# A change to a kernel

A Trainium2 kernel in raw Bass. Each change is traced through the code before it is run; then its result is given, and at the end why.

## The inputs

The reference program's inputs, by name, type and shape:

~~~text
x: float32 [8, 128, 128]
ctx_768: float32 [8, 128, 96]
mask_BxS_bf1: bool [8, 128]
mask_BxS2_bf1: bool [8, 128]
mask_BxS2_bk0: bool [8, 128]
L0_attn_Wq: float32 [128, 1024]
L0_attn_Wk: float32 [128, 1024]
L0_attn_Wv: float32 [128, 1024]
L0_attn_Wo: float32 [1024, 128]
L0_xattn_Wq: float32 [128, 512]
L0_xattn_Wk: float32 [96, 512]
L0_xattn_Wv: float32 [96, 512]
L0_xattn_Wout: float32 [512, 128]
L0_xattn_bout: float32 [128]
L0_ffn_router_w: float32 [8, 128]
L0_ffn_w1: float32 [8, 128, 512]
L0_ffn_b1: float32 [8, 512]
L0_ffn_w2: float32 [8, 512, 128]
L0_ffn_b2: float32 [8, 128]
L1_attn_Wq: float32 [16, 128, 64]
L1_attn_Wk: float32 [16, 128, 64]
L1_attn_Wv: float32 [16, 128, 64]
L1_attn_proj_w: float32 [128, 1024]
L1_attn_proj_b: float32 [128]
L1_xattn_Wq: float32 [128, 128]
L1_xattn_Wk: float32 [96, 128]
L1_xattn_Wv: float32 [96, 128]
L1_xattn_W_film_in: float32 [128, 256]
L1_xattn_b_film_in: float32 [256]
L1_xattn_W_film_out: float32 [128, 256]
L1_xattn_b_film_out: float32 [256]
L1_xattn_g_norm_in: float32 [128]
L1_xattn_b_norm_in: float32 [128]
L1_xattn_g_norm_out: float32 [128]
L1_xattn_b_norm_out: float32 [128]
L1_xattn_g_ffn: float32 [128]
L1_xattn_b_ffn: float32 [128]
L1_xattn_W1: float32 [128, 512]
L1_xattn_b1: float32 [512]
L1_xattn_W2: float32 [512, 128]
L1_xattn_b2: float32 [128]
L1_xattn_log_dt: float32 [128]
L1_xattn_A_re: float32 [128, 64]
L1_xattn_A_im: float32 [128, 64]
L1_xattn_C_re: float32 [128, 64]
L1_xattn_C_im: float32 [128, 64]
L1_xattn_D_skip: float32 [128]
L1_xattn_mod_gate: float32 []
L1_ffn_wqkv: float32 [2, 128, 1536]
L1_ffn_q_scale: float32 [2, 64]
L1_ffn_k_scale: float32 [2, 64]
L1_ffn_wo: float32 [2, 512, 128]
L1_ffn_ln_g: float32 [2, 128]
L1_ffn_ln_b: float32 [2, 128]
L1_ffn_w1: float32 [2, 128, 682]
L1_ffn_b1: float32 [2, 682]
L1_ffn_w2: float32 [2, 341, 128]
L1_ffn_b2: float32 [2, 128]
L2_attn_Wq: float32 [128, 128]
L2_attn_bq: float32 [128]
L2_attn_Wk: float32 [128, 128]
L2_attn_bk: float32 [128]
L2_attn_Wv: float32 [128, 128]
L2_attn_bv: float32 [128]
L2_attn_Wo: float32 [128, 128]
L2_attn_bo: float32 [128]
L2_attn_rel_k_emb: float32 [257, 8]
L2_attn_rel_v_emb: float32 [257, 8]
L2_xattn_Wq: float32 [128, 128]
L2_xattn_Wk: float32 [96, 128]
L2_xattn_Wv: float32 [96, 128]
L2_xattn_Wo: float32 [128, 128]
L2_ffn_gate_w: float32 [128, 8]
L2_ffn_w1: float32 [8, 128, 512]
L2_ffn_w2: float32 [8, 512, 128]
L3_attn_Wq_down: float32 [128, 1024]
L3_attn_Wk_down: float32 [128, 1024]
L3_attn_Wv_down: float32 [128, 1024]
L3_attn_Wq_up_c: float32 [64, 4]
L3_attn_Wq_up_e: float32 [64, 4]
L3_attn_Wk_up_c: float32 [64, 4]
L3_attn_Wk_up_e: float32 [64, 4]
L3_attn_Wv_up: float32 [64, 8]
L3_attn_Wc: float32 [128, 128]
L3_xattn_ln_x_g: float32 [96]
L3_xattn_ln_x_b: float32 [96]
L3_xattn_ln_l_g: float32 [128]
L3_xattn_ln_l_b: float32 [128]
L3_xattn_qn_g: float32 [64]
L3_xattn_kn_g: float32 [64]
L3_xattn_Wq: float32 [128, 128]
L3_xattn_Wkv: float32 [256, 96]
L3_xattn_Wlkv: float32 [256, 128]
L3_xattn_Wo: float32 [128, 128]
L3_xattn_bo: float32 [128]
L3_ffn_w_g: float32 [128, 8]
L3_ffn_c_fc: float32 [8, 128, 512]
L3_ffn_c_proj: float32 [8, 512, 128]
~~~

## The kernel

This version passes the check below. Parts that the changes do not touch are left out, as marked.

~~~python
import itertools
from contextlib import ExitStack
import numpy as np
import concourse.bass as bass
from concourse import mybir
LAYERS = (0, 1, 2, 3, 4, 5, 6, 7, 8, 9, 10, 11)
ALU = mybir.AluOpType
ACT = mybir.ActivationFunctionType
F32 = mybir.dt.float32
BF16 = mybir.dt.bfloat16
AX_X = mybir.AxisListType.X
ds = bass.ds
P = 128
B = 8
PAIRS = B // 2
D = 128
CTX = 96
BANK = 512
# ... lines 19 to 21 left out
    def __init__(self, sem, names, base=0):
        self.sem, self.names, self.now, self.base = sem, list(names), 0, base
        self.last_turn, self.left_out = None, []
        assert len(set(self.names)) == len(self.names)
    def leave_out(self, turn, names):
        self.last_turn, self.left_out = turn, [n for n in names if n in self.names]
    def turn(self):
        return len(self.names)
# ... lines 30 to 42 left out
    def at(self, name, it=0):
        place = self.names.index(name)
        if isinstance(it, int) and it == self.last_turn:
            place -= sum(n in self.left_out for n in self.names[:place])
        return (it + 1) * len(self.names) + (self.base + place + 1)
class Core:
    def __init__(self, nc, ctx):
        self.nc, self.ctx, self.counts = nc, ctx, {}
        self.ln_sem = {n: self.sem(f"ln_{n}") for n in ("dve", "pool", "pe", "act")}
        self.ln_passed = dict.fromkeys(self.ln_sem, 0)
    def sbuf(self, name, shape, dt=F32):
        return self.ctx.enter_context(self.nc.sbuf_tensor(name, shape, dt))
    def sem(self, name):
        return self.ctx.enter_context(self.nc.semaphore(name))
    def marks(self, name, names):
        return Marks(self.sem(name), names)
    def count(self, name):
        if name not in self.counts:
            self.counts[name] = Count(self.sem(name))
        self.counts[name].base = self.counts[name].raised
        return self.counts[name]
    def loop_marks(self, name, names, loops):
        count = self.count(name)
# ... lines 66 to 74 left out
    def load_table(self, func):
        self.nc.scalar.activation(self.unused[:, :], self.ones[:, 0:1], func)
# ... lines 77 to 81 left out
    def __init__(self, tensor):
        self.tensor, self.at = tensor, 0
    def take(self, *shape):
        n = int(np.prod(shape))
        ap = self.tensor[:, self.at:self.at + n]
        self.at += n
        assert self.at <= self.tensor.shape[1], self.at
        if len(shape) == 2:
            ap = ap.rearrange("p (a b) -> p a b", a=shape[0])
        if len(shape) == 3:
            ap = ap.rearrange("p (a b c) -> p a b c", a=shape[0], b=shape[1])
        return ap
def for_heads(bias, n=4):
    return bias.unsqueeze(1).broadcast_to([bias.shape[0], n, bias.shape[1]])
def layer_l0_xattn(core, tag, w):
    nc, ps, norm = core.nc, core.ps, NormInBlock(core)
    H, K = 8, 64
    CH = H * K // P
# ... lines 100 to 105 left out
    shift, prob = c.take(2, BANK), c.take(H, P)
# ... lines 107 to 110 left out
    half = lambda h: slice(h * BANK, h * BANK + BANK)
    (ones_set, x_out, biased, filled, emptied, scores, tops, shifted, turned, exped, valued, inverse, normed, added) = (
        core.count(n) for n in (
            "ones_set", "x_out", "x_biased", "bank_filled", "bank_emptied", "attn_scores", "attn_tops", "attn_shifted",
            "attn_turned", "attn_exped", "attn_valued", "attn_inverse", "attn_normed", "attn_added"))
    TURNS = range(-1, B + 2)
    first = [("k", 0, i) for i in range(CH)] + [("v", 0), ("q", 0, 0), ("q", 0, 1)]
# ... lines 118 to 126 left out
    with nc.Block(tag, no_gpsimd_drain=True) as block:
# ... lines 128 to 288 left out
class Count:
    def __init__(self, sem):
        self.sem, self.raised, self.base = sem, 0, 0
    def up(self, by=1):
        self.raised += by
        return by
    def at(self, n, by=1):
        return self.base + (n + 1) * by
class NormInBlock:
    EVENTS = ("stats", "aggr", "eps", "rstd", "xn", "turned")
    def __init__(self, core, src=None, out=None, earlier=None):
        self.core, self.nc = core, core.nc
        self.src, self.out = core.x if src is None else src, core.xn if out is None else out
        self.halves = 0 if earlier is None else earlier.halves + 2
        counts = [core.count(f"norm_{n}") for n in self.EVENTS] if earlier is None else earlier.counts
        self.counts = counts
        self.stats, self.aggr, self.eps, self.rstd, self.xn, self.turned = counts
    def batch(self, count, b):
        return count.at(self.halves * (B // 2) + b)
    def half(self, count, h):
        return count.at(self.halves + h)
    def dve_stats(self, dve, h):
        nc, core, half = self.nc, self.core, B // 2
# ... lines 312 to 321 left out
        core, half = self.core, B // 2
# ... lines 323 to 327 left out
    def dve(self, dve):
        for h in range(2):
            self.dve_stats(dve, h)
        for h in range(2):
            self.dve_xn(dve, h)
    def pool(self, pool, h):
        core, half = self.core, B // 2
        pool.wait_ge(self.eps.sem, self.half(self.eps, h))
        rows = slice(half * h, half * h + half)
        self.nc.gpsimd.tensor_tensor(core.ln_rstd[:, rows], core.ln_ve[:, rows], core.ln_half[:, rows], ALU.pow) \
            .then_inc(self.rstd.sem, self.rstd.up())
    def pe(self, pe, h, bank):
        for b in range(B // 2 * h, B // 2 * (h + 1)):
            pe.wait_ge(self.xn.sem, self.batch(self.xn, b))
            t = self.nc.tensor.transpose(self.core.ps[bank][:, b % 4 * P:(b % 4 + 1) * P], self.out[:, b, :],
                                         self.core.ident[:, :])
        t.then_inc(self.turned.sem, self.turned.up())
class SmallHeads:
    STEPS = 2 * B
    EVENTS = ("scores", "tops", "shifted", "turned", "exped", "valued", "outs", "back", "inverse", "normed",
              "turned_out", "outT", "projected", "added")
    def __init__(self, core, c, wo, more=None, o=None):
        self.core, self.nc, self.wo = core, core.nc, wo
# ... lines 351 to 356 left out
        self.prob = self.take_prob(c)
# ... lines 358 to 488 left out
    def act(self, act, scale):
        for p in range(self.STEPS + 3):
            if p < self.STEPS:
                self.act_exp(act, p, scale)
            if p % 2 == 0 and 0 <= (p - 4) // 2 < B:
                self.act_outT(act, (p - 4) // 2, 7)
            if p % 2 == 0 and 0 <= (p - 2) // 2 < B:
                self.act_outs(act, (p - 2) // 2)
def layer_l2_xattn(core, tag, w):
    nc, ps, norm = core.nc, core.ps, NormInBlock(core)
# ... lines 499 to 502 left out
    ones_set, keys_made, values_made, keys_out, keys_read, keys_out1, values_out, x_out, queries_made, queries_out = (
        core.count(n) for n in ("ones_set", "keys_made", "values_made", "keys_out", "keys_read",
                                                "keys_out1", "values_out", "x_out", "queries_made", "queries_out"))
    half = lambda h: slice(h * BANK, h * BANK + BANK)
    made = lambda bank: ps[bank][:, :].rearrange("p (b h d) -> p b h d", b=4, h=16)
    with nc.Block(tag, no_gpsimd_drain=True) as block:
        @block.gpsimd
        def _(pool):
            nc.gpsimd.memset(sm.vaug[:, :, :, 8:9], 1.0).then_inc(ones_set.sem, ones_set.up())
            for h in range(2):
                norm.pool(pool, h)
            pool.wait_ge(keys_read.sem, keys_read.at(0))
            for i in range(4):
                nc.gpsimd.tensor_scalar(sm.km[:, i, half(1)], keys, of_four[:, i:i + 1], None, ALU.mult) \
                    .then_inc(keys_out1.sem, keys_out1.up())
# ... lines 518 to 576 left out
def layer_l3_attn(core, tag, w):
    nc, ps, norm = core.nc, core.ps, NormInBlock(core)
    c = Carve(core.scratch)
    down = [w.take(8, P) for _ in range(3)]
# ... lines 581 to 586 left out
    (ones_set, eff_made, eff_out, x_out, made, rotated, k_summed, q_summed, keys_out, values_made, values_out) = (
        core.count(n) for n in ("ones_set", "eff_made", "eff_out", "x_out", "made", "rotated",
                                                "k_summed", "q_summed", "keys_out", "values_made", "values_out"))
    half = lambda h: slice(h * BANK, h * BANK + BANK)
    ORDER = (("k", eff_k[:, 0, :]), ("ks", eff_k[:, 1, :]), ("q", eff_q[:, 0, :]), ("qs", eff_q[:, 1, :]))
    with nc.Block(tag, no_gpsimd_drain=True) as block:
# ... lines 593 to 683 left out
class Link:
    def __init__(self, eng, chain):
        self.eng, self.chain, self.n = eng, chain, 0
    def __call__(self, *instructions):
        for ins in instructions:
            ins.then_inc(self.chain.sem, self.chain.up())
            self.n += 1
        self.eng.wait_ge(self.chain.sem, self.chain.at(self.n - 1))
def unit(m, name, n, it, units):
    return m.at(f"{name}{n % units}", it if n >= 0 else it - 1)
class Route:
    BANK_OF_SCORES = 7
    def __init__(self, core, tag, c, w):
        self.core, self.nc, self.tag = core, core.nc, tag
        self.wr, self.tri = w.take(8), w.take(P)
        self.gates, self.val, self.prob = c.take(8, B), c.take(B, 8), c.take(B, 8)
        self.spare, self.top, self.col, self.total = c.take(B, 16), c.take(B, 8), c.take(B), c.take(B)
        self.picks, self.before = [c.take(B, 8) for _ in range(2)], [c.take(B, 8) for _ in range(2)]
        self.chain, self.scored, self.shifted, self.exped, self.picked, self.counted, self.done = (
            core.count(f"route_{n}") for n in ("chain", "logits", "shifted", "exp", "picks", "counts", "by_token"))
    def scores(self, n=0):
        at = 64 * n
        return self.core.ps[self.BANK_OF_SCORES][:, at:at + 64]
    def by_batch(self, ap):
        return ap.rearrange("p (b e) -> p b e", e=8)
    def pe(self, pe):
        for b in range(B):
            mm = self.nc.tensor.matmul(self.scores()[:, b * 8:(b + 1) * 8], self.core.xnT[:, b * P:(b + 1) * P], self.wr,
                                       start=True, stop=True)
        mm.then_inc(self.scored.sem, self.scored.up())
    def pe_counts(self, pe):
        pass
    def act(self, act):
        act.wait_ge(self.shifted.sem, self.shifted.at(0))
        self.nc.scalar.activation(self.prob, self.prob, ACT.Exp).then_inc(self.exped.sem, self.exped.up())
    def dve_shift(self, dve, link):
        nc, scores = self.nc, self.by_batch(self.scores())
# ... lines 721 to 724 left out
    def dve(self, dve):
        nc, prob, pick = self.nc, self.prob, self.picks[0]
        link = Link(dve, self.chain)
        self.dve_shift(dve, link)
        dve.wait_ge(self.exped.sem, self.exped.at(0))
        link(nc.vector.tensor_reduce(self.col, prob, AX_X, ALU.add))
        link(nc.vector.reciprocal(self.col, self.col))
        link(nc.vector.tensor_tensor(prob, prob, over_experts(self.col), ALU.mult))
        pick_top(nc, link, prob, self.spare, self.top, pick, 2, -1.0)
        link(nc.vector.tensor_tensor(pick, pick, prob, ALU.mult))
        link(nc.vector.tensor_tensor(self.total, self.top[:, :, 0], self.top[:, :, 1], ALU.add))
# ... lines 736 to 744 stand in the diff
            self.nc.tensor.matmul(self.scores(k), self.tri, self.picks[k].rearrange("p b e -> p (b e)"),
                                  start=True, stop=False)
            mm = self.nc.tensor.matmul(self.scores(k), self.core.ones[:, :],
# ... lines 748 to 765 stand in the diff
            link(nc.vector.tensor_tensor(before[0][:, b, :], before[0][:, b - 1, :], first[:, b - 1, :], ALU.add))
        link(nc.vector.tensor_tensor(before[1][:, 0, :], before[0][:, B - 1, :], first[:, B - 1, :], ALU.add))
        for b in range(1, B):
            v = nc.vector.tensor_tensor(before[1][:, b, :], before[1][:, b - 1, :], second[:, b - 1, :], ALU.add)
# ... lines 770 to 782 stand in the diff
    E, HC = 8, 4
    UNITS, COUNTS_AT, ASIDE_AT = 2 * E, 2, 4
    UP_BANKS, Y_BANKS = (0, 1, 2, 3), (4, 5, 6)
    wa, wb = [c.take(HC * P) for _ in range(2)], [c.take(HC, D) for _ in range(2)]
    hT = [c.take(HC, BANK) for _ in range(2)]
    half = lambda h: slice(h * BANK, h * BANK + BANK)
    x_out, up_made, up_out, down_made, added = (core.count(n) for n in (
        "x_out", "expert_up", "expert_act", "expert_down", "expert_added"))
    loads = [core.count(f"expert_weights{s}") for s in range(2)]
    with nc.Block(tag, no_gpsimd_drain=True) as block:
        @block.sync
        def _(sp):
            for e in range(E):
                if e >= 2:
                    sp.wait_ge(down_made.sem, down_made.at(2 * (e - 2) + 1))
                load = loads[e % 2]
                sp.dma_start(wa[e % 2], w1[e]).then_inc(load.sem, load.up(16))
                sp.dma_start(wb[e % 2].rearrange("p c d -> p (c d)"), w2[e]).then_inc(load.sem, load.up(16))
        @block.gpsimd
        def _(pool):
            for h in range(2):
                norm.pool(pool, h)
            if other is not None:
                pool.wait_ge(norm.xn.sem, norm.batch(norm.xn, B - 1))
                for h in range(2):
                    other.pool(pool, h)
        @block.tensor
        def _(pe):
            def up(u):
                e, h = u // 2, u % 2
                if h == 0:
                    pe.wait_ge(loads[e % 2].sem, loads[e % 2].at(e // 2, 32))
                for i in range(HC):
                    if u > 0:
                        pe.wait_ge(up_out.sem, up_out.at((u - 1) * HC + i))
                    nc.tensor.matmul(ps[UP_BANKS[i]][:, :], wa[e % 2][:, i * P:(i + 1) * P], core.xnT[:, half(h)],
                                     start=True, stop=True).then_inc(up_made.sem, up_made.up())
            def down(u):
                e, h = u // 2, u % 2
                pe.wait_ge(up_out.sem, up_out.at(u * HC + HC - 1))
                if u >= 3:
                    pe.wait_ge(added.sem, added.at(u - 3))
                for t in range(4):
                    for i in range(HC):
                        mm = nc.tensor.matmul(ps[Y_BANKS[u % 3]][:, t * P:(t + 1) * P], hT[h][:, i, t * P:(t + 1) * P],
# ... lines 828 to 856 left out
        def _(dve):
# ... lines 858 to 863 left out
            for u in range(UNITS):
# ... lines 865 to 867 left out
                if u >= 2:
                    dve.wait_ge(added.sem, added.at(u - 2))
# ... lines 870 to 874 left out
                v.then_inc(added.sem, added.up())
def pe_logits(core, pe, tag, wr, done):
    pe.wait_ge(*core.w_loaded[tag])
    for b in range(B):
        mm = core.nc.tensor.matmul(core.ps[0][:, b * 8:(b + 1) * 8], core.xnT[:, b * P:(b + 1) * P], wr,
                                   start=True, stop=True)
    mm.then_inc(done.sem, done.up())
def over_experts(col):
    return col.unsqueeze(2).broadcast_to([P, B, 8])
def dve_softmax(core, dve, link, prob, col, logits_done, shifted, exp_done, done):
# ... lines 885 to 888 left out
    nc.vector.tensor_tensor(prob, logits, over_experts(col), ALU.subtract).then_inc(shifted.sem, shifted.up())
# ... lines 890 to 892 left out
    nc.vector.tensor_tensor(prob, prob, over_experts(col), ALU.mult).then_inc(done.sem, done.up())
    dve.wait_ge(done.sem, done.at(0))
# ... lines 895 to 899 left out
    link(m)
    link(nc.vector.memset(top[:, :, k:8], low))
    for b in range(B):
        m = nc.vector.match_replace(spare[:, b, :], top[:, b, :], spare[:, b, :], low)
    link(m)
    link(nc.vector.tensor_tensor(out, values, spare[:, :, 0:8], ALU.not_equal))
def layer_l2_ffn(core, tag, w, w1, w2):
    c = Carve(core.scratch)
# ... lines 908 to 915 stand in the diff
    CAP = int(P * 2.0 / E) + 1
    N = B * CAP
    PARTS = ((0, 3), (3, 6), (6, 8))
    c = Carve(core.scratch)
    wr, b1, b2, tri, order = w.take(E), w.take(E, HC), w.take(E), w.take(P), w.take(CAP)
    placed, scored = w.take(B, E, CAP), w.take(B, E, CAP)
    given = [w.take(B, P)[0:CAP * (last - first)] for first, last in PARTS]
    wa, wb = c.take(E, HC * P), c.take(E, HC, D)
    taken, yT = c.take(E, B, CAP), c.take(B, E, CAP)
    hT = [c.take(HC, N) for _ in range(2)]
    y = c.take(B, D)
    prob, col, mask, place = c.take(B, E), c.take(B), c.take(B, E), c.take(B, E)
    own, left, top = c.take(P)[0:64, :], c.take(P)[0:64, :], c.take(8)[0:64, :]
    UP_BANKS, DOWN_BANKS, TURN_BANK, OUT_BANKS = (0, 1, 2), (3, 4), 5, (6, 7)
    half = lambda h: slice(h * BANK, h * BANK + BANK)
    flat = lambda ap: ap.rearrange("p a b -> p (a b)")
    (chain, logits_done, shifted, exp_done, ready, turned, chosen, back, masked, counted, x_out, weights_loaded, found,
     weighed, gathered, copied, up, gelu, down, down_out, filled, emptied, spread, added) = (
        core.count(n) for n in (
            "route_chain", "route_logits", "route_shifted", "route_exp", "route_by_token", "route_by_expert",
            "route_chosen", "route_gates", "route_picks", "route_counts", "x_out", "rows_loaded", "attn_tops",
            "attn_shifted", "attn_scores", "qk_out", "attn_projected", "attn_exped", "attn_valued", "attn_outs",
            "bank_filled", "bank_emptied", "attn_turned", "attn_added"))
    turns = [("given", k, h) for k in range(3) for h in range(2)] + [("out", k, h) for k in range(3) for h in range(2)]
    at = {1: {0: turns[0], 1: turns[1]}, 2: {0: turns[2], 1: turns[3]}, 3: {0: turns[4], 1: turns[5]},
          5: {0: turns[6], 1: turns[7]}, 7: {0: turns[8], 1: turns[9]}, 9: {0: turns[10], 1: turns[11]}}
    spread_at = {6: 0, 8: 1, 10: 2}
    with nc.Block(tag, no_gpsimd_drain=True) as block:
        @block.sync
        def _(sp):
            for n in range(2):
                four = slice(4 * n, 4 * n + 4)
                sp.dma_start(wa[:, four, :], w1[four].rearrange("e p f -> p e f")) \
                    .then_inc(weights_loaded.sem, weights_loaded.up(16))
                sp.dma_start(wb[:, four].rearrange("p e c d -> p e (c d)"), w2[four].rearrange("e p f -> p e f")) \
                    .then_inc(weights_loaded.sem, weights_loaded.up(16))
        @block.gpsimd
        def _(pool):
            for h in range(2):
                norm.pool(pool, h)
            pool.wait_ge(weighed.sem, weighed.at(3))
            conv_kernels(core, pool, 2)
        @block.tensor
        def _(pe):
# ... lines 960 to 981 left out
            def turn(task):
                kind, k, h = task
# ... lines 984 to 986 left out
                first, last = PARTS[k]
# ... lines 988 to 1047 left out
        def _(dve):
# ... lines 1049 to 1067 left out
            spots = [a.rearrange("p b e c -> p (b e) c") for a in (placed, scored)]
# ... lines 1069 to 1078 left out
            def empty(task):
                kind, k, h = task
# ... lines 1081 to 1102 left out
def layer_l0_attn(core, tag, w):
    nc, ps, norm = core.nc, core.ps, NormInBlock(core)
    CH, K = 8, 64
    c = Carve(core.scratch)
    wqT, wo, wk, wvT = w.take(CH, P), w.take(CH, D), w.take(CH * P), w.take(CH, P)
    both = c.take(2 * CH, D)
    ek, ekT, us, gg, mm = c.take(CH, P), c.take(CH * P), c.take(CH * P), c.take(CH, D), c.take(D)
    top, tot, inv = c.take(2, CH), c.take(2, CH), c.take(2, CH)
    K_BANKS, T_BANKS, U_BANKS, G_BANKS = (0, 1), (2, 3), (4, 5), (6, 7)
    half = lambda h: slice(h * BANK, h * BANK + BANK)
# ... lines 1113 to 1115 left out
     sums_act, heads_made, inverse, scaled, joined, joined_out, projected, added) = (
        core.count(n) for n in (
            "x_out", "keys_out1", "keys_out", "keys_made", "attn_tops", "attn_exped", "attn_turned", "qk_out",
            "exped_left", "queries_made", "queries_out", "attn_shifted", "attn_scores", "attn_inverse", "attn_normed",
            "attn_valued", "attn_outs", "attn_projected", "attn_added"))
    with nc.Block(tag, no_gpsimd_drain=True) as block:
        @block.gpsimd
        def _(pool):
            for h in range(2):
                norm.pool(pool, h)
            conv_kernels(core, pool, 0)
# ... lines 1127 to 1265 left out
def layer_l1_attn(core, tag, w):
    nc, ps, norm = core.nc, core.ps, NormInBlock(core)
    H, K, UNITS, STEPS = 16, 64, B // 2, 2 * B
# ... lines 1269 to 1275 left out
    shift, prob = c.take(2, BANK), c.take(8, P)
# ... lines 1277 to 1280 left out
    tokens = lambda ap: ap.rearrange("p (b t) -> p b t", b=2)
    rows = lambda n: slice(K * n, K * n + K)
    half = lambda h: slice(h * BANK, h * BANK + BANK)
    (ones_set, x_out, filled, emptied, stored, loaded0, loaded1, scores, tops, shifted, turned, exped, valued, inverse,
     normed, added) = (
        core.count(n) for n in (
            "ones_set", "x_out", "bank_filled", "bank_emptied", "v_stored", "v_loaded0", "v_loaded1",
            "attn_scores", "attn_tops", "attn_shifted", "attn_turned", "attn_exped", "attn_valued", "attn_inverse",
            "attn_normed", "attn_added"))
# ... lines 1290 to 1302 left out
    with nc.Block(tag, no_gpsimd_drain=True) as block:
# ... lines 1304 to 1329 left out
        def _(pe):
# ... lines 1331 to 1336 left out
            def project(u, m):
# ... lines 1338 to 1342 left out
                else:
                    weight, first = (wq, 4 * (m - 4)) if m < 8 else (wk, 4 * (m - 8))
# ... lines 1345 to 1353 left out
            for n in TURNS:
# ... lines 1355 to 1363 left out
                if 0 <= n + 1 < STEPS:
                    u, first = (n + 1) // 4, (n + 1) % 4 * 4
# ... lines 1366 to 1494 left out
    def __init__(self, core, out):
        super().__init__(core, out=out)
        self.first, self.chained = core.count("norm_first"), core.count("chained")
    def pool(self, pool, h):
        core, tt, rows = self.core, self.nc.gpsimd.tensor_tensor, slice(B // 2 * h, B // 2 * (h + 1))
# ... lines 1500 to 1502 left out
        link = Link(pool, self.chained)
# ... lines 1504 to 1509 left out
def layer_l3_xattn(core, tag, w):
    nc, ps = core.nc, core.ps
    H, K, STEPS = 2, 64, B // 2
# ... lines 1513 to 1521 left out
    shift, prob = c.take(2, BANK), c.take(8, P).rearrange("p (h n) t -> p h n t", h=2)
# ... lines 1523 to 1997 left out
def layer_l1_ffn(core, tag, w):
    nc, ps = core.nc, core.ps
    DEPTH, HID, H, K, HF = 2, 341, 8, 64, D // 2
    WIDTHS = [P, P, HID - 2 * P]
    CHUNKS = len(WIDTHS)
# ... lines 2003 to 2005 left out
    GATED_BANKS, DOWN_BANK = (((0, 1), (2, 3), (0, 1)), ((2, 3), (6, 7), (2, 3))), (5, 1)
# ... lines 2007 to 2207 left out
            def down(d, h):
                pe.wait_ge(gated.sem, gated.at(chunk_at(d, h, CHUNKS - 1)))
                for t in range(4):
                    for i, m in enumerate(WIDTHS):
                        mm = nc.tensor.matmul(ps[DOWN_BANK[h]][:, t * P:(t + 1) * P], hT[h][0:m, i, t * P:(t + 1) * P],
                                              w2[d][0:m, i, :], start=(i == 0), stop=(i == CHUNKS - 1))
                mm.then_inc(down_made.sem, down_made.up())
# ... lines 2215 to 2391 left out
            def add(d, g):
                dve.wait_ge(projected.sem, projected.at(g))
                if d > 0:
                    dve.wait_ge(joined.sem, joined.at(2 * (d - 1) + g % 8 // 4))
                nc.vector.tensor_tensor(res[:, g % 8, :], res[:, g % 8, :], ps[O_BANKS[1]][:, Y_AT:Y_AT + D], ALU.add) \
                    .then_inc(added.sem, added.up())
# ... lines 2398 to 2492 left out
SSM = 64
TAPS = 16
SEGMENTS = P // TAPS
# ... lines 2496 to 2527 left out
def conv_kernels(core, pool, part):
    nc, s = core.nc, core.ssm
    N, R, S = SSM, TAPS, SEGMENTS
# ... lines 2531 to 2534 left out
    wa = c.take(S, 2 * N)
# ... lines 2536 to 2582 left out
class StateSpace:
    def __init__(self, core):
# ... lines 2585 to 2594 left out
def top_attention(core, tag, c, spare, toe, wq, wk, wv, film, film_bias, gate, g_in, b_in, u, scale_out, shift_out):
    nc, ps, norm = core.nc, core.ps, NormInBlock(core)
    H, K, TOP = 4, 32, 32
# ... lines 2598 to 2621 left out
        def _(sp):
            sp.dma_start(core.conv_dram.ap(), core.conv_kp).then_inc(taps.sem, 16)
            sp.wait_ge(taps.sem, taps.base + 16)
            CHN = 16
            for n in range(D // CHN):
                src = bass.AP(tensor=core.conv_dram.ap().tensor, offset=n * CHN * 2 * P,
                              ap=[[1, P], [2 * P, CHN], [1, P]])
                sp.dma_start(toe[:, n * CHN:(n + 1) * CHN, :], src).then_inc(rows.sem, 16)
# ... lines 2630 to 2836 left out
def state_space_out(core, tag, c, toe, u, scale_out, shift_out, w1, w2, b1, b2, gf, bf, g_out, b_out):
    nc, ps = core.nc, core.ps
    GROUPS, HC = D // 16, 4
    mid = NormInBlock(core, c.take(B, D), core.xn)
    y = mid.src
    last = NormInBlock(core, u, core.xn, earlier=mid)
    turns = c.take(2 * 4, P)
    hT = [toe[:, 16 * n:16 * n + 16, :].rearrange("p (i a) t -> p i (a t)", i=HC) for n in range(2)]
# ... lines 2845 to 2851 left out
    with nc.Block(tag, no_gpsimd_drain=True) as block:
# ... lines 2853 to 2922 left out
        def _(dve):
# ... lines 2924 to 2938 left out
            for h in range(2):
# ... lines 2940 to 2942 left out
                nc.vector.tensor_tensor(part, part, ps[4 + h][:, :], ALU.add).then_inc(summed.sem, summed.up())
                dve.wait_ge(summed.sem, summed.at(h))
# ... lines 2945 to 2947 left out
                dve.wait_ge(last.xn.sem, last.batch(last.xn, B // 2 * h + B // 2 - 1))
# ... lines 2949 to 2951 left out
                nc.vector.tensor_tensor(core.x[:, in_half(h), :], core.x[:, in_half(h), :], part, ALU.add) \
                    .then_inc(added.sem, added.up())
def layer_l1_xattn(core, tag, w):
# ... lines 2955 to 2957 left out
    w1, w2, b1, b2, gf, bf = w.take(4 * P), w.take(4, D), w.take(4), w.take(D), w.take(1), w.take(1)
# ... lines 2959 to 2965 left out
def wide(*parts):
    out = []
    for a in parts:
        a = np.asarray(a)
        a = a.reshape(a.shape[0], -1)
        out.append(np.pad(a, ((0, P - a.shape[0]), (0, 0))))
    return np.ascontiguousarray(np.concatenate(out, 1))
def rows(a):
    a = np.asarray(a)
    return a.reshape(-1, P, a.shape[-1]).transpose(1, 0, 2).reshape(P, -1)
def lay_weights(i):
    g = {k: np.asarray(v) for k, v in i.items()}
    every = lambda a: np.broadcast_to(a[None], (P, a.shape[0]))
    lay = {}
    lay["l0_xattn"] = wide(g["L0_xattn_Wq"], g["L0_xattn_Wk"], g["L0_xattn_Wv"],
                           rows(g["L0_xattn_Wout"]), every(g["L0_xattn_bout"]))
    of_four = (np.arange(P)[:, None] % 32 // 8 == np.arange(4)[None, :]).astype(np.float32)
# ... lines 2983 to 2989 stand in the diff
    heads = lambda a: a.transpose(1, 0, 2).reshape(D, 16 * 64)
    proj = g["L1_attn_proj_w"].T.reshape(16, 64, D).transpose(1, 0, 2)
    lay["l1_attn"] = wide(*[heads(g[f"L1_attn_W{n}"]) for n in "qkv"], np.concatenate([proj, proj]),
                          g["L1_attn_proj_b"][:, None])
    twice = lambda a: np.concatenate([a, a])[:, None]
    lkv = g["L3_xattn_Wlkv"].T
    lay["l3_xattn"] = wide(g["L3_xattn_Wq"].T, lkv, g["L3_xattn_Wkv"].T, g["L3_xattn_Wo"].T, every(g["L3_xattn_bo"]),
                           *[g[f"L3_xattn_ln_{n}"][:, None] for n in ("x_g", "x_b", "l_g", "l_b")],
                           twice(g["L3_xattn_qn_g"]), twice(g["L3_xattn_kn_g"]))
    parts = [*xpos_tables(), np.eye(P, k=1, dtype=np.float32)]
# ... lines 3000 to 3019 left out
    placed = np.where(of_four > 0, g[n + "bq"][:, None], 0).astype(np.float32)
# ... lines 3021 to 3060 left out
def build(nc, x_in, ctx_in, ctxk_in, masks_in, text_in, ssm_in, out, weights, experts):
    names = [LAYER_NAMES[n] for n in LAYERS]
    with ExitStack() as ctx:
# ... lines 3064 to 3078 left out
        core.scratch = core.sbuf("scratch", [P, SCRATCH])
        wbuf = [core.sbuf(f"weights{n}", [P, WEIGHTS]) for n in range(2)]
        core.conv_kp = core.sbuf("conv_kernels_sb", [P, 2 * P])[:, :]
        core.ssm = StateSpace(core)
        core.unused = core.sbuf("unused", [P, 1])
        core.ln_half = core.sbuf("ln_half", [P, B])
        core.ident_bf, core.causal_bf = core.sbuf("ident_bf", [P, P], BF16), core.sbuf("causal_bf", [P, P], BF16)
        core.band_bf = core.sbuf("band_bf", [P, P], BF16)
        core.ones_bf = core.sbuf("ones_bf", [P, P], BF16)
        core.key_bias, core.lat_key_bias = core.sbuf("key_bias", [P, B * P], BF16), core.sbuf("lat_bias", [P, B, 2 * P], BF16)
        core.ps = [ctx.enter_context(nc.psum_tensor(f"bank{n}", [P, BANK], F32)) for n in range(8)]
# ... lines 3090 to 3101 stand in the diff
            eng.dma_start(wbuf[n % 2][:, 0:width], weights[name]).then_inc(buffer_loaded[n % 2], 16)
        with nc.Block("start", no_gpsimd_drain=True) as block:
            @block.sync
            def _(sp):
                sp.dma_start(core.ssm.inputs, ssm_in).then_inc(core.ssm.loaded, 16)
                sp.dma_start(wbuf[0][:, 0:FIRST], weights[names[0]][:, 0:FIRST]).then_inc(core.first_loaded, 16)
                sp.dma_start(core.x[:, :, :], x_in.rearrange("b s d -> s b d")).then_inc(core.x_loaded, 16)
                sp.dma_start(wbuf[0][:, FIRST:first_width], weights[names[0]][:, FIRST:]).then_inc(buffer_loaded[0], 16)
                sp.dma_start(core.ctxT[:CTX, :], ctx_in).then_inc(core.inputs_loaded, 16)
                sp.dma_start(core.mask_bytes[:, :], masks_in.broadcast_to([P, 2 * B * P])) \
# ... lines 3112 to 3117 stand in the diff
            @block.vector
            def _(dve):
# ... lines 3120 to 3125 stand in the diff
                nc.gpsimd.memset(core.ident_bf[:, :], 0.0).then_inc(constants, 1)
                nc.gpsimd.memset(core.causal_bf[:, :], 0.0).then_inc(constants, 1)
                nc.gpsimd.memset(core.band_bf[:, :], 0.0).then_inc(constants, 1)
                pool.wait_ge(constants, 3)
                nc.gpsimd.affine_select(out=core.ident_bf[:, :], in_=core.ident_bf[:, :], compare_op=ALU.not_equal,
                                        fill=1.0, base=0, pattern=[[-1, P]], channel_multiplier=1)
                nc.gpsimd.affine_select(out=core.causal_bf[:, :], in_=core.causal_bf[:, :], compare_op=ALU.is_ge,
                                        fill=-FAR, base=0, pattern=[[-1, P]], channel_multiplier=1)
                nc.gpsimd.affine_select(out=core.band_bf[:, :], in_=core.band_bf[:, :], compare_op=ALU.is_ge,
                                        fill=-FAR, base=0, pattern=[[-1, P]], channel_multiplier=1) \
                    .then_inc(constants, 1)
                pool.wait_ge(constants, 4)
                nc.gpsimd.affine_select(out=core.band_bf[:, :], in_=core.band_bf[:, :], compare_op=ALU.is_ge,
                                        fill=-FAR, base=64, pattern=[[1, P]], channel_multiplier=-1)
                nc.gpsimd.memset(core.ident[:, :], 0.0).then_inc(prepared, 1)
# ... lines 3141 to 3153 left out
        with nc.Block("finish", no_gpsimd_drain=True) as block:
            @block.sync
            def _(sp):
                sp.dma_start(out.rearrange("b s d -> s b d"), core.x[:, :, :]).then_inc(stored, 16)
                sp.wait_ge(stored, 16)
# ... lines 3159 to 3163 left out
def kernel(**inputs):
# ... lines 3165 to 3175 left out
    lay = lay_weights(g)
# ... lines 3177 to 3189 left out
~~~

## The check

Each version is built for the chip and then run in the instruction-level simulator with its race detector on. The run must end, and the outputs must be finite and agree with the reference within bounds. A version can fail by a data race, a semaphore race, a deadlock, NaN or inf, wrong values, a read of memory that it has not written, or a refusal by the build. The simulator fills memory that was never written with NaN and refuses most reads of bytes that still belong to an earlier tile.

## Change 1, to the kernel above

~~~diff
--- before.py
+++ after.py
@@ -736,9 +736,21 @@
         link(nc.vector.reciprocal(self.total, self.total))
         nc.vector.tensor_tensor(self.gates.rearrange("p e b -> p b e"), pick, over_experts(self.total), ALU.mult) \
             .then_inc(self.done.sem, self.done.up())
-class RouteWithCapacity(Route):
+class RouteToPlaces(Route):
     CAP = int(2 * 1.25 * B * P // 8)
     CAP += CAP % 2
+    FIRST, LAST = 2, 7
+    ROWS = (LAST - FIRST) * CAP
+    def __init__(self, core, tag, c, w):
+        super().__init__(core, tag, c, w)
+        n = self.LAST - self.FIRST
+        self.first_row, self.unread = w.take(2 * B, n), w.take(2 * B)
+        self.both = c.take(2 * B, 8)
+        self.picks = [self.both[:, B * k:B * k + B, :] for k in range(2)]
+        self.spots, self.row, self.given = c.take(2 * B, n), c.take(2 * B), c.take(2 * B)
+        self.placed, self.sourced = core.count("route_chosen"), core.count("route_gates")
+    def by_choice(self, ap):
+        return ap.rearrange("p (k e) -> p k e", e=8)
     def pe_counts(self, pe):
         pe.wait_ge(self.picked.sem, self.picked.at(0))
         for k in range(2):
@@ -748,18 +760,14 @@
                                        self.before[k].rearrange("p b e -> p (b e)"), start=False, stop=True)
         mm.then_inc(self.counted.sem, self.counted.up())
     def dve(self, dve):
-        nc, val, prob, before = self.nc, self.val, self.prob, self.before
+        nc, val, prob, before, both = self.nc, self.val, self.prob, self.before, self.both
         first, second = self.picks
-        link = Link(dve, self.chain)
+        some = slice(self.FIRST, self.LAST)
+        link = self.link = Link(dve, self.chain)
         self.dve_shift(dve, link)
         link(nc.vector.tensor_copy(val, self.by_batch(self.scores())))
         pick_top(nc, link, val, self.spare, self.top, second, 2, -3.0e38)
         pick_top(nc, link, val, self.spare, self.top, first, 1, -3.0e38)
-        dve.wait_ge(self.exped.sem, self.exped.at(0))
-        link(nc.vector.tensor_tensor(prob, prob, second, ALU.mult))
-        link(nc.vector.tensor_reduce(self.total, prob, AX_X, ALU.add))
-        link(nc.vector.reciprocal(self.total, self.total))
-        link(nc.vector.tensor_tensor(prob, prob, over_experts(self.total), ALU.mult))
         link(nc.vector.tensor_tensor(second, second, first, ALU.subtract))
         link(nc.vector.memset(before[0][:, 0, :], 0.0))
         for b in range(1, B):
@@ -770,13 +778,33 @@
             if b < B - 1:
                 link(v)
         v.then_inc(self.picked.sem, self.picked.up())
+        dve.wait_ge(self.exped.sem, self.exped.at(0))
+        link(nc.vector.tensor_tensor(val, first, second, ALU.add))
+        link(nc.vector.tensor_tensor(prob, prob, val, ALU.mult))
+        link(nc.vector.tensor_reduce(self.total, prob, AX_X, ALU.add))
+        link(nc.vector.reciprocal(self.total, self.total))
+        link(nc.vector.tensor_tensor(prob, prob, over_experts(self.total), ALU.mult))
         dve.wait_ge(self.counted.sem, self.counted.at(0))
+        counts = self.by_choice(self.core.ps[self.BANK_OF_SCORES][:, 0:2 * B * 8])
+        link(nc.vector.scalar_tensor_tensor(out=both, in0=counts, scalar=self.CAP + 0.5, in1=both, op0=ALU.is_lt,
+                                            op1=ALU.mult))
+        link(nc.vector.tensor_tensor(self.spots, counts[:, :, some], self.first_row, ALU.add))
+        link(nc.vector.tensor_tensor(self.spots, self.spots, both[:, :, some], ALU.mult))
+        link(nc.vector.tensor_reduce(self.row, self.spots, AX_X, ALU.add))
+        link(nc.vector.tensor_tensor(self.row, self.row, self.unread, ALU.add))
+        nc.vector.tensor_copy(self.core.places[:, :], self.row).then_inc(self.placed.sem, self.placed.up())
+        link(nc.vector.tensor_tensor(val, first, second, ALU.add))
+        nc.vector.tensor_tensor(self.gates.rearrange("p e b -> p b e"), val, prob, ALU.mult) \
+            .then_inc(self.done.sem, self.done.up())
+    def dve_sources(self, dve):
+        nc, both = self.nc, self.both
+        some = slice(self.FIRST, self.LAST)
+        link = self.link
+        link(nc.vector.tensor_scalar(self.core.sources[:, :], self.row, self.ROWS - 1.0, None, ALU.min))
         for k in range(2):
-            link(nc.vector.scalar_tensor_tensor(out=self.picks[k], in0=self.by_batch(self.scores(k)),
-                                                scalar=self.CAP + 0.5, in1=self.picks[k], op0=ALU.is_lt, op1=ALU.mult))
-        link(nc.vector.tensor_tensor(first, first, second, ALU.add))
-        nc.vector.tensor_tensor(self.gates.rearrange("p e b -> p b e"), first, prob, ALU.mult) \
-            .then_inc(self.done.sem, self.done.up())
+            link(nc.vector.tensor_tensor(self.spots[:, B * k:B * k + B, :], self.picks[k][:, :, some],
+                                         self.prob[:, :, some], ALU.mult))
+        nc.vector.tensor_reduce(self.given, self.spots, AX_X, ALU.add).then_inc(self.sourced.sem, self.sourced.up())
 def mixture(core, tag, c, w1, w2, act_func, route, aside=None):
     nc, ps, x, norm = core.nc, core.ps, core.x, NormInBlock(core)
     other = None if aside is None else NormInBlock(core, aside, aside, earlier=norm)
@@ -908,8 +936,200 @@
     mixture(core, tag, c, w1, w2, ACT.Gelu_apprx_tanh, Route(core, tag, c, w),
             aside=core.ctxk)
 def layer_l3_ffn(core, tag, w, w1, w2):
+    nc, ps, x, norm = core.nc, core.ps, core.x, NormInBlock(core)
+    E, HC = 8, 4
     c = Carve(core.scratch)
-    mixture(core, tag, c, w1, w2, ACT.Gelu, RouteWithCapacity(core, tag, c, w))
+    route = RouteToPlaces(core, tag, c, w)
+    CAP, FIRST, LAST, ROWS = route.CAP, route.FIRST, route.LAST, route.ROWS
+    TILES = -(-ROWS // P)
+    dense = lambda experts: [(e, h) for e in experts for h in range(2)]
+    jobs = dense(range(FIRST)) + [(e, None) for e in range(FIRST, LAST)] + dense(range(LAST, E))
+    A, Z = 2 * FIRST, 2 * FIRST + LAST - FIRST
+    COUNTS_AT = 1
+    UP_BANKS, Y_BANKS, TURN_BANK = (0, 1, 2, 3), (4, 5, 6), 7
+    wa, wb = c.take(E, HC * P), c.take(E, HC, D)
+    hT = [c.take(HC, BANK) for _ in range(2)]
+    taken, takenT = c.take(TILES, D), c.take(TILES * P)
+    made, back = [c.take(3, D) for _ in range(FIRST, LAST)], c.take(2 * B, D)
+    half = lambda h: slice(h * BANK, h * BANK + BANK)
+    flat = lambda ap: ap.rearrange("p a b -> p (a b)")
+    groups = [slice(g, min(g + 4, TILES)) for g in range(0, TILES, 4)]
+    x_out, up_made, up_out, down_made, added, filled, emptied = (core.count(n) for n in (
+        "x_out", "expert_up", "expert_act", "expert_down", "expert_added", "bank_filled", "bank_emptied"))
+    loads = [core.count(f"expert_weights{n}") for n in range(2)] + [core.count("rows_loaded")]
+    load_of = lambda e: loads[min(e, 2)]
+    put, stored = core.count("rows_put"), core.count("rows_stored")
+    fetched = [core.count(f"rows_fetched{g}") for g in range(4)]
+    returned = [core.count(f"rows_returned{g}") for g in range(4)]
+    N = lambda j: BANK if jobs[j][1] is not None else CAP
+    with nc.Block(tag, no_gpsimd_drain=True) as block:
+        @block.sync
+        def _(sp):
+            for e in range(2):
+                sp.dma_start(wa[:, e, :], w1[e]).then_inc(loads[e].sem, loads[e].up(16))
+                sp.dma_start(flat(wb[:, e]), w2[e]).then_inc(loads[e].sem, loads[e].up(16))
+            for rest in (slice(2, 5), slice(5, 8)):
+                sp.dma_start(wa[:, rest, :], w1[rest].rearrange("e p f -> p e f")) \
+                    .then_inc(loads[2].sem, loads[2].up(16))
+                sp.dma_start(wb[:, rest].rearrange("p e c d -> p e (c d)"), w2[rest].rearrange("e p f -> p e f")) \
+                    .then_inc(loads[2].sem, loads[2].up(16))
+            sp.wait_ge(put.sem, put.at(2 * B - 1, 16))
+            for g, tiles in enumerate(groups):
+                sp.dma_start(taken[:, tiles, :], core.taken_dram[tiles.start * P:tiles.stop * P, :]
+                             .rearrange("(t p) d -> p t d", p=P)).then_inc(fetched[g].sem, fetched[g].up(16))
+            for j in range(A, Z):
+                s = j - A
+                sp.wait_ge(added.sem, added.at(j))
+                sp.dma_start(core.made_dram[s * CAP:s * CAP + 2 * P, :].rearrange("(t p) d -> p t d", p=P),
+                             made[s][:, 0:2, :]).then_inc(stored.sem, stored.up(16))
+                sp.dma_start(core.made_dram[s * CAP + 2 * P:s * CAP + CAP, :], made[s][0:CAP - 2 * P, 2, :]) \
+                    .then_inc(stored.sem, stored.up(16))
+        @block.gpsimd
+        def _(pool):
+            for h in range(2):
+                norm.pool(pool, h)
+            pool.wait_ge(core.taken_cleared, 16)
+            pool.wait_ge(norm.xn.sem, norm.batch(norm.xn, B - 1))
+            pool.wait_ge(route.placed.sem, route.placed.at(0))
+            for b in range(B):
+                for k in range(2):
+                    n = B * k + b
+                    nc.gpsimd.indirect_dma_start(core.taken_dram, bass.IndirectOffsetOnAxis(core.places[:, n:n + 1], 0),
+                                                 core.xn[:, b, :], None).then_inc(put.sem, put.up(16))
+            pool.wait_ge(route.sourced.sem, route.sourced.at(0))
+            pool.wait_ge(stored.sem, stored.at(2 * (LAST - FIRST) - 1, 16))
+            for b in range(B):
+                for k in range(2):
+                    n = B * k + b
+                    nc.gpsimd.indirect_dma_start(back[:, n, :], None, core.made_dram,
+                                                 bass.IndirectOffsetOnAxis(core.sources[:, n:n + 1], 0)) \
+                        .then_inc(returned[b // 2].sem, returned[b // 2].up(16))
+        @block.tensor
+        def _(pe):
+            def up(j):
+                e, h = jobs[j]
+                pe.wait_ge(load_of(e).sem, load_of(e).at(0, 32) if e < 2 else load_of(e).at(0, 64))
+                tokens = takenT[:, (e - FIRST) * CAP:(e - FIRST) * CAP + CAP] if h is None else core.xnT[:, half(h)]
+                for i in range(HC):
+                    if j > 0:
+                        pe.wait_ge(up_out.sem, up_out.at((j - 1) * HC + i))
+                    nc.tensor.matmul(ps[UP_BANKS[i]][:, 0:N(j)], wa[:, e, i * P:(i + 1) * P], tokens,
+                                     start=True, stop=True).then_inc(up_made.sem, up_made.up())
+            def down(j):
+                e, h = jobs[j]
+                pe.wait_ge(up_out.sem, up_out.at(j * HC + HC - 1))
+                if j >= 3:
+                    pe.wait_ge(added.sem, added.at(j - 3))
+                for t in range(0, N(j), P):
+                    n = min(P, N(j) - t)
+                    for i in range(HC):
+                        mm = nc.tensor.matmul(ps[Y_BANKS[j % 3]][0:n, t:t + P], hT[j % 2][:, i, t:t + n], wb[:, e, i, :],
+                                              start=(i == 0), stop=(i == HC - 1))
+                mm.then_inc(down_made.sem, down_made.up())
+            def turn(g):
+                pe.wait_ge(fetched[g].sem, fetched[g].at(0, 16))
+                if g == 0:
+                    pe.wait_ge(route.done.sem, route.done.at(0))
+                else:
+                    pe.wait_ge(emptied.sem, emptied.at(g - 1))
+                for t in range(groups[g].start, groups[g].stop):
+                    m = nc.tensor.transpose(ps[TURN_BANK][:, t % 4 * P:(t % 4 + 1) * P], taken[:, t, :], core.ident[:, :])
+                m.then_inc(filled.sem, filled.up())
+            for h in range(2):
+                norm.pe(pe, h, Y_BANKS[h])
+            pe.wait_ge(*core.w_loaded[tag])
+            pe.wait_ge(x_out.sem, x_out.at(1))
+            route.pe(pe)
+            for j in range(A):
+                up(j)
+                if j == COUNTS_AT:
+                    route.pe_counts(pe)
+                if j > 0:
+                    down(j - 1)
+            down(A - 1)
+            turn(0)
+            for j in range(A, len(jobs) + 1):
+                if j < Z:
+                    pe.wait_ge(emptied.sem, emptied.at(min(j - A, 3)))
+                if j < len(jobs):
+                    up(j)
+                if j - A < 3:
+                    turn(j - A + 1)
+                if j > A:
+                    down(j - 1)
+        @block.scalar
+        def _(act):
+            core.load_table(ACT.Exp)
+            act.wait_ge(norm.turned.sem, norm.half(norm.turned, 0))
+            nc.scalar.copy(core.xnT[:, half(0)], ps[Y_BANKS[0]][:, :]).then_inc(x_out.sem, x_out.up())
+            route.act(act)
+            core.load_table(ACT.Gelu)
+            for j in range(len(jobs)):
+                if j >= 2:
+                    act.wait_ge(down_made.sem, down_made.at(j - 2))
+                for i in range(HC):
+                    act.wait_ge(up_made.sem, up_made.at(j * HC + i))
+                    nc.scalar.activation(hT[j % 2][:, i, 0:N(j)], ps[UP_BANKS[i]][:, 0:N(j)], ACT.Gelu) \
+                        .then_inc(up_out.sem, up_out.up())
+        @block.vector
+        def _(dve):
+            def add(j):
+                e, h = jobs[j]
+                dve.wait_ge(down_made.sem, down_made.at(j))
+                bank = ps[Y_BANKS[j % 3]]
+                if h is None:
+                    s = j - A
+                    n = CAP - 2 * P
+                    nc.vector.tensor_copy(flat(made[s][:, 0:2, :]), bank[:, 0:2 * P])
+                    v = nc.vector.tensor_copy(made[s][0:n, 2, :], bank[0:n, 2 * P:3 * P])
+                else:
+                    if j >= 2 and jobs[j - 2][1] is not None:
+                        dve.wait_ge(added.sem, added.at(j - 2))
+                    for t in range(4):
+                        b = 4 * h + t
+                        v = nc.vector.scalar_tensor_tensor(
+                            out=x[:, b, :], in0=bank[:, t * P:(t + 1) * P], scalar=route.gates[:, e, b:b + 1],
+                            in1=x[:, b, :], op0=ALU.mult, op1=ALU.add)
+                v.then_inc(added.sem, added.up())
+            def empty(g):
+                dve.wait_ge(filled.sem, filled.at(g))
+                n = (groups[g].stop - groups[g].start) * P
+                nc.vector.tensor_copy(takenT[:, 4 * P * g:4 * P * g + n], ps[TURN_BANK][:, 0:n]) \
+                    .then_inc(emptied.sem, emptied.up())
+            def take_back(g):
+                dve.wait_ge(returned[g].sem, returned[g].at(0, 64))
+                for k in range(2):
+                    if k == 1:
+                        dve.wait_ge(summed.sem, summed.at(g))
+                    for b in (2 * g, 2 * g + 1):
+                        n = B * k + b
+                        v = nc.vector.scalar_tensor_tensor(out=x[:, b, :], in0=back[:, n, :],
+                                                           scalar=route.given[:, n:n + 1], in1=x[:, b, :],
+                                                           op0=ALU.mult, op1=ALU.add)
+                    if k == 0:
+                        v.then_inc(summed.sem, summed.up())
+            summed = core.count("rows_summed")
+            norm.dve(dve)
+            dve.wait_ge(norm.turned.sem, norm.half(norm.turned, 1))
+            dve.wait_ge(x_out.sem, x_out.at(0))
+            nc.vector.tensor_copy(core.xnT[:, half(1)], ps[Y_BANKS[1]][:, :]).then_inc(x_out.sem, x_out.up())
+            route.dve(dve)
+            dve.wait_ge(route.done.sem, route.done.at(0))
+            for j in range(A):
+                add(j)
+            route.dve_sources(dve)
+            for g in range(3):
+                empty(g)
+            for j in range(A, Z):
+                add(j)
+                if j == A:
+                    empty(3)
+            for j in range(Z, len(jobs)):
+                add(j)
+            dve.wait_ge(added.sem, added.at(len(jobs) - 1))
+            dve.wait_ge(route.sourced.sem, route.sourced.at(0))
+            for g in range(4):
+                take_back(g)
 def layer_l0_ffn(core, tag, w, w1, w2):
     nc, ps, norm = core.nc, core.ps, NormInBlock(core)
     E, HC = 8, 4
@@ -2983,7 +3203,10 @@
     lay["l2_xattn"] = wide(*[g[f"L2_xattn_W{n}"] for n in "qkvo"], of_four)
     lay["l2_ffn"] = wide(g["L2_ffn_gate_w"])
     tri = np.triu(np.ones((P, P), np.float32))
-    lay["l3_ffn"] = wide(g["L3_ffn_w_g"], tri)
+    cap, first, last = RouteToPlaces.CAP, RouteToPlaces.FIRST, RouteToPlaces.LAST
+    unread = RouteToPlaces.ROWS + np.arange(2 * B)[None, :] * P + np.arange(P)[:, None]
+    first_row = (np.arange(last - first) * cap - 1)[None, None, :] - unread[:, :, None]
+    lay["l3_ffn"] = wide(g["L3_ffn_w_g"], tri, first_row.astype(np.float32), unread.astype(np.float32))
     lay["l0_ffn"] = wide(g["L0_ffn_router_w"].T, g["L0_ffn_b1"].reshape(8, 4, P).transpose(2, 0, 1),
                          g["L0_ffn_b2"].T, tri, np.broadcast_to(np.arange(1, 34, dtype=np.float32), (P, 33)))
     lay["l0_attn"] = wide(rows(g["L0_attn_Wq"].T), rows(g["L0_attn_Wo"]), g["L0_attn_Wk"], rows(g["L0_attn_Wv"].T))
@@ -3090,12 +3313,18 @@
         buffer_loaded = [core.sem(f"weights{n}_loaded") for n in range(2)]
         core.w_loaded = {name: (buffer_loaded[n % 2], 16 * (n // 2 + 1)) for n, name in enumerate(names)}
         core.conv_dram = nc.dram_tensor("conv_kernels", (P, 2 * P), F32, kind="Internal")
+        core.taken_dram = nc.dram_tensor("rows_of_tokens", (RouteToPlaces.ROWS + 2 * B * P, D), F32, kind="Internal").ap()
+        core.made_dram = nc.dram_tensor("rows_of_experts", (RouteToPlaces.ROWS, D), F32, kind="Internal").ap()
+        core.places = core.sbuf("places", [P, 2 * B], mybir.dt.uint32)
+        core.sources = core.sbuf("sources", [P, 2 * B], mybir.dt.uint32)
+        core.zeros = core.sbuf("zeros", [P, D])
+        core.taken_cleared = core.sem("rows_cleared")
         core.v_dram = nc.dram_tensor("values", (2, P, 16 * 64), F32, kind="Internal")
         core.first_loaded, core.x_loaded, core.inputs_loaded = (
             core.sem(n) for n in ("first_weights_loaded", "x_loaded", "inputs_loaded"))
         prepared, stored = core.sem("constants_ready"), core.sem("out_stored")
         FIRST, first_width = 2 * 8 * P, weights[names[0]].shape[1]
-        constants = core.sem("bf_constants_cleared")
+        constants, zeros_made = core.sem("bf_constants_cleared"), core.sem("zeros_made")
         def load_weights(eng, n):
             name = names[n]
             width = weights[name].shape[1]
@@ -3112,6 +3341,10 @@
                     .then_inc(core.inputs_loaded, 16)
                 sp.dma_start(core.text_bytes[:, :], text_in).then_inc(core.inputs_loaded, 16)
                 sp.dma_start(core.ctxk[:, :, :], ctxk_in.rearrange("b s d -> s b d")).then_inc(core.inputs_loaded, 16)
+                sp.wait_ge(zeros_made, 1)
+                n = -(-RouteToPlaces.ROWS // P)
+                sp.dma_start(core.taken_dram[0:n * P, :].rearrange("(t p) d -> p t d", p=P),
+                             core.zeros[:, :].unsqueeze(1).broadcast_to([P, n, D])).then_inc(core.taken_cleared, 16)
             @block.scalar
             def _(act):
                 conv_angles_act(core, act)
@@ -3120,6 +3353,7 @@
                 conv_angles_dve(core, dve)
             @block.gpsimd
             def _(pool):
+                nc.gpsimd.memset(core.zeros[:, :], 0.0).then_inc(zeros_made, 1)
                 nc.gpsimd.memset(core.ln_half[:, :], -0.5)
                 nc.gpsimd.memset(core.ones_bf[:, :], 1.0)
                 nc.gpsimd.memset(core.lat_key_bias[:, :, P:], 0.0)
~~~

### Trace

1. The hunks, in order.
 - `RouteWithCapacity` becomes `RouteToPlaces`: new `first_row`, `unread` (weights), `both`, `spots`, `row`, `given` (scratch), counts `route_chosen` and `route_gates`.
 - `RouteToPlaces.dve`: gate arithmetic moves after `picked`; row numbers go to `core.places`. New `dve_sources`.
 - `layer_l3_ffn`: its own block, banks 0-3 up, 4-6 down, 7 turns; scatter to `taken_dram`, gather from `made_dram`.
 - `lay["l3_ffn"]` gains two tables.
 - `build`: two DRAM tensors, `places`, `sources`, `zeros`, two semaphores.
 - Start block: clearing DMA on SP and a memset on Pool.

2. Constants. `int(2 * 1.25 * B * P // 8)` is 320, already even. `ROWS` = 5·320 = 1600, `TILES` = 13, groups are tiles 0-3, 4-7, 8-11, 12. `jobs` holds 4 dense, 5 routed and 2 dense entries, so A=4, Z=9 and the length is 11.

3. Does the weight layout match the takes? `wide(w_g, tri, first_row, unread)` gives 8, 128, 80, 16 columns. The takes are `w.take(8)`, `w.take(P)`, `w.take(2 * B, n)`, `w.take(2 * B)`, the same order, with `(128,16,5)` flattened row-major. DVE does not wait on `w_loaded` itself, but PE does before `route.pe`, and DVE waits `scored` (in the left-out `dve_shift`) and then visibly `counted` from PE. Ordered.

4. Row numbers. `first_row` = 320s − 1 − unread. A kept pick with inclusive count c gives `(c + first_row)·1 + unread` = 320s + c − 1, in 0..1599. A dropped pick, or one outside experts 2..6, gives `unread` = 1600 + 128n + p, up to 3647; the tensor has 1600+2048 = 3648 rows. All values are exact in fp32 and each index is distinct, across scatters as well. The Trainium skill's DMA page says a scatter's indices must be unique within one DMA; they are.

5. Are the 16 scatters a write-write race? All write `core.taken_dram` with nothing between them, but the rows named are disjoint by step 4. Whether the detector takes the real rows or the whole tensor is not printed. By actual bytes it closes; a residue of risk stays.

6. Chain order in `RouteToPlaces.dve`. `picked` is raised by the last `before[1]` add. PE reads `picks` and `before`; DVE meanwhile only reads `first` and `second` and writes `val`, whose earlier readers were linked. `both` is overwritten after `dve.wait_ge(self.counted.sem, ...)`. `spots` is linked, then `row`. `counts` is `ps[7][:, 0:128]` as 16 by 8, so row n = 8k+b, agreeing with `scores(k)` at 64k and with `picks[k]`. One PSUM input per instruction, so legal. `gates` rises `done`, and DVE waits for it before `add(0)`.

7. `dve_sources`: `sources` = min(row, 1599), linked. `spots` is rewritten after its linked reduction. `given` raises `sourced`, which follows the wait on `sources`, so Pool sees finished indices. For a dropped pick `given` is 0 and row 1599 is finite, so the addition is zero.

8. Clear before scatter. SP waits `zeros_made` 1, raised by Pool's memset, and clears 13·128 = 1664 rows. Pool waits `taken_cleared` 16 before scattering. The fetch reads exactly rows 0..1663. Rows beyond are never read, so no unwritten byte is fetched. Each fetch follows `put.at(15, 16)` = base+256, the full total of 16 DMAs; no partial count is used.

9. Does any loop deadlock? PE: up(0), up(1), counts, down(0), up(2), down(1), up(3), down(2), down(3), turn(0). up(1) needs `up_out` 0..3 from ACT, after `route.act`, which needs `shifted`, which needs `route.pe`, already issued. counts needs `picked`, which needs no later PE work. down(3) waits added(0). turn(0) waits `fetched[0]`, fed by Pool after `placed`, before any add. DVE runs adds 0-3, then `dve_sources`, then empties 0, 1, 2.
 j=4: emptied(0), up(4), turn(1). j=5: emptied(1), up(5), turn(2), down(4). j=6: emptied(2), up(6), turn(3), down(5), which waits added(2). DVE then has down_made(4) for add(4) and filled(3) for empty(3). j=7 waits emptied(3), reached. down(7) waits added(4). Last trip j=11 runs only down(10), which waits added(7). ACT j=6 waits down_made(4), issued before up(6). No cycle.

10. Columns of `takenT`: s=0 reads 0..319 (group 0); s=1 reads 320..639 (groups 0, 1, emptied(1) held); s=2 reads 640..959 (emptied(2)); s=3 reads 960..1279 and s=4 1280..1599 (emptied(3)). All held.

11. Banks. Bank 7 holds logits, counts, then turns: turn(0) waits `route.done`, after the last count read; turn(g) waits emptied(g−1). Banks 4 and 5 are copied out before `x_out.at(1)`. `down(j)` waits added(j−3) for its bank. Routed `down` at t=256 writes `[0:64, 256:384]`, and `add` reads that region and columns 0..255 only. `hT[j % 2]` is rewritten after down_made(j−2).

12. Is `x` stale in add(9)? `jobs[7]` is routed, so the wait on added(j−2) is skipped, and `x[:, 0:4]` was written by add(2). add(9) waits down_made(9), and PE's down(9) first waited added(6), which covers add(2). Likewise add(10) through added(7). Closed by that detour.

13. Routed store. `made[s]` rows 0..255 and 256..319 of each 320 go out after `added.at(j)`; ten DMAs, `stored.at(9, 16)` = base+160. All 1600 rows are written before any gather. `returned[g].at(0, 64)` takes four DMAs of 16, exactly the four that b = 2g, 2g+1 and k = 0, 1 raise. In `take_back`, k=1 waits `summed.at(g)`, and the first pass follows added(10).

14. Space. Scratch: route 896, weights 8192, `hT` 4096, `taken` and `takenT` 3328, `made` 1920, `back` 2048, total 20480 floats. `SCRATCH` is in left-out lines, so `take`'s assertion cannot be tested. The semaphore total cannot be formed either; 13 are added.

15. Forecast. No fault follows from the printed lines. The riskiest new access is the data-dependent scatter into `taken_dram`, closed by the distinct `unread` rows, `taken_cleared` and `put.at(2 * B - 1, 16)`. What remains is the detector's view of unordered scatters and the unseen space limit. A pass is expected.

Verdict before the run: it passes the check (chance of passing: 72 in 100).

### Result

The version passed the check.

## Why change 1 passed

A near version failed with a semaphore race:

~~~text
SemaphoreRace: DVE (I-14834) waits for semaphore $228 rows_stored >= 32, which can be met by SP (I-14073) (incremented it to 16), SP (I-14074) (incremented it to 32) and also by SP (I-14076) (incremented it to 48), SP (I-14077) (incremented it to 64): on hardware the wait may pass after either.
~~~

From that version to this one:

~~~diff
--- before.py
+++ after.py
@@ -951,5 +951,5 @@
     hT = [c.take(HC, BANK) for _ in range(2)]
     taken, takenT = c.take(TILES, D), c.take(TILES * P)
-    made, back = [c.take(3, D) for _ in range(2)], c.take(2 * B, D)
+    made, back = [c.take(3, D) for _ in range(FIRST, LAST)], c.take(2 * B, D)
     half = lambda h: slice(h * BANK, h * BANK + BANK)
     flat = lambda ap: ap.rearrange("p a b -> p (a b)")
@@ -982,6 +982,6 @@
                 sp.wait_ge(added.sem, added.at(j))
                 sp.dma_start(core.made_dram[s * CAP:s * CAP + 2 * P, :].rearrange("(t p) d -> p t d", p=P),
-                             made[s % 2][:, 0:2, :]).then_inc(stored.sem, stored.up(16))
-                sp.dma_start(core.made_dram[s * CAP + 2 * P:s * CAP + CAP, :], made[s % 2][0:CAP - 2 * P, 2, :]) \
+                             made[s][:, 0:2, :]).then_inc(stored.sem, stored.up(16))
+                sp.dma_start(core.made_dram[s * CAP + 2 * P:s * CAP + CAP, :], made[s][0:CAP - 2 * P, 2, :]) \
                     .then_inc(stored.sem, stored.up(16))
         @block.gpsimd
@@ -1080,9 +1080,7 @@
                 if h is None:
                     s = j - A
-                    if s >= 2:
-                        dve.wait_ge(stored.sem, stored.at(2 * (s - 2) + 1, 16))
                     n = CAP - 2 * P
-                    nc.vector.tensor_copy(flat(made[s % 2][:, 0:2, :]), bank[:, 0:2 * P])
-                    v = nc.vector.tensor_copy(made[s % 2][0:n, 2, :], bank[0:n, 2 * P:3 * P])
+                    nc.vector.tensor_copy(flat(made[s][:, 0:2, :]), bank[:, 0:2 * P])
+                    v = nc.vector.tensor_copy(made[s][0:n, 2, :], bank[0:n, 2 * P:3 * P])
                 else:
                     if j >= 2 and jobs[j - 2][1] is not None:
~~~

The easiest place to break was the store path of the five routed experts, which keeps several DMAs in flight on `stored`. Each has its own buffer, `made, back = [c.take(3, D) for _ in range(FIRST, LAST)], c.take(2 * B, D)`, so DVE never overwrites one that a DMA may still read, and needs no wait on `stored`. The one wait left, Pool's `stored.at(2 * (LAST - FIRST) - 1, 16)`, is base+160, the sum of all ten increments; only all ten completions can meet it.

The near version had two buffers and `made[s % 2]`. Before expert s=2 reused the first, DVE waited on `stored.at(2 * (s - 2) + 1, 16)`, which is 32. SP had only to see `added.at(5)` to issue the pair for s=1, so four DMAs could be raising `rows_stored`. The message names those two pairs: to 16 and 32, and to 48 and 64.

The rule stands in the message, and the Trainium skill's DMA page agrees: with two DMAs in flight on one semaphore, a later one's early engine completions can fill an earlier one's count. The near version was not run on a chip.

The trace in hindsight. The forecast was right. Step 13 decided it: ten stores, one wait at base+160. It did not ask whether a `made` buffer is reused, which is the risk the near version shows.

Step 6 is false in "DVE meanwhile only reads `first` and `second` and writes `val`": after `picked`, DVE also writes `prob` and `total`. PE's count matmuls read neither, so the conclusion stands. The numbers 1664 rows, 20480 floats and 13 semaphores recount correctly.

The pass settles step 5's doubt about unordered scatters to distinct rows, for this checker and these inputs, and step 14's space and semaphore doubts, which rested on left-out lines. Step 3's `scored` wait also rested on left-out lines.

To carry over. When buffers are rotated behind DMAs that share one completion semaphore, check that each increment a wait does not count is ordered after the wait or after the increments it counts; otherwise the count can be met by a later DMA.
